# A change to a kernel

A Trainium2 kernel in raw Bass. Each change is traced through the code before it is run; then its result is given, and at the end why.

## The inputs

From the reference program:

~~~python
kernel_name = 'mk_rec_standalone_d1_rec_r8_3c8f42'
~~~

The reference program's inputs, by name, type and shape:

~~~text
r_dense: float32 [2048, 13]
r_sparse_idx: int32 [2048, 26]
L0_rec_emb: float32 [26, 12500, 64]
L0_rec_Wb0: float32 [13, 512]
L0_rec_bb0: float32 [512]
L0_rec_Wb1: float32 [512, 256]
L0_rec_bb1: float32 [256]
L0_rec_Wb2: float32 [256, 64]
L0_rec_bb2: float32 [64]
L0_rec_Wt0: float32 [415, 512]
L0_rec_bt0: float32 [512]
L0_rec_Wt1: float32 [512, 256]
L0_rec_bt1: float32 [256]
L0_rec_Wt2: float32 [256, 1]
L0_rec_bt2: float32 [1]
~~~

## The kernel

This version passes the check below. Lines that stand in the diff are not repeated here, as marked.

~~~python
from contextlib import ExitStack
import concourse.bass as bass
from concourse import mybir
import numpy as np
ALU = mybir.AluOpType
# ... lines 6 to 11 stand in the diff
VOCAB = 12500
DIM = 64
DENSE = 13
B0, B1 = 512, 256
T0, T1 = 512, 256
STEP = 2 * P
STEPS = BATCH // STEP
CHUNK = 4 * P
CHUNKS = BATCH // CHUNK
FIRST_CHUNKS = CHUNKS // 2
VECS = TABLES + 1
DSLOT = TABLES
SLOTS = 32
DELTAS = (VECS - 1) // 2
WRAP = VECS + DELTAS
PAIR_TILES = 3
PAIR_ROWS = DELTAS * VECS // PAIR_TILES
D_ROWS = DIM + 1
# ... lines 30 to 40 stand in the diff
    for delta in range(1, DELTAS + 1):
        for i in range(VECS):
            j = (i + delta) % VECS
            hi, lo = max(i, j), min(i, j)
            tile, row = divmod((delta - 1) * VECS + i, PAIR_ROWS)
            order[tile, row] = DIM + hi * (hi - 1) // 2 + lo
# ... lines 47 to 54 stand in the diff
        def ps(name, shape):
            return ctx.enter_context(nc.psum_tensor(name, shape, F32))
        def sem(name):
            return ctx.enter_context(nc.semaphore(name))
        wb0_sb = sb("wb0_sb", [DENSE, B0])
        wb1_sb = sb("wb1_sb", [P, B0 // P, B1])
        wb2_sb = sb("wb2_sb", [P, B1 // P, DIM])
        wt0_sb = sb("wt0_sb", [P, PAIR_TILES + 1, T0])
        wt1_sb = sb("wt1_sb", [P, T0 // P, T1])
        bb0_sb = sb("bb0_sb", [P, B0 // P])
        bb1_sb = sb("bb1_sb", [P, B1 // P])
        bb2_sb = sb("bb2_sb", [DIM, 1])
        bt1_sb = sb("bt1_sb", [1, T1])
        wt2_sb = sb("wt2_sb", [P, T1])
        bt2_sb = sb("bt2_sb", [P, 1])
        ident = sb("ident", [P, P])
        ones = sb("ones", [P, P])
        idx_raw = sb("idx_raw", [P, STEPS * STEP_COLS], I32)
        idx_neg = sb("idx_neg", [P, STEPS * STEP_COLS], I32)
# ... lines 74 to 79 stand in the diff
        d_all = sb("d_all", [DIM, BATCH])
        d_t = sb("d_t", [D_ROWS, 2, P])
        rows = sb("rows", [P, TABLES, 2 * DIM])
        vecs_st = sb("vecs_st", [P, P, SLOTS])
        vecs_mv = sb("vecs_mv", [P, P, 2, VECS])
        gram_s = [sb(f"gram_s{u}", [P, WRAP * SLOTS]) for u in range(2)]
        feat = sb("feat", [P, 2, DELTAS * VECS])
        feat_t = sb("feat_t", [PAIR_ROWS, 2, PAIR_TILES, P])
        ht0_t = sb("ht0_t", [P, T0 // P, P])
        ht1_w = sb("ht1_w", [P, T1])
        logits = sb("logits", [P, 2 * STEPS])
        probs = sb("probs", [P, 2 * STEPS])
        ps_turn = [ps(f"ps_turn{b}", [P, 4, P]) for b in range(2)]
        ps_gram = ps("ps_gram", [P, 2, 512])
        ps_feat = [ps(f"ps_feat{u}", [P, 4, P]) for u in range(2)]
        ps_t0 = ps("ps_t0", [P, 512])
        ps_t1 = ps("ps_t1", [P, 512])
        idx_loaded = sem("idx_loaded")
        idx_rest_loaded = sem("idx_rest_loaded")
        bottom_loaded = sem("bottom_loaded")
        top_loaded = sem("top_loaded")
        base_ready = sem("base_ready")
        filled = sem("filled")
        table_ready = sem("table_ready")
        ident_ready = sem("ident_ready")
        pads_ready = sem("pads_ready")
        idx_done = sem("idx_done")
        head_staged = sem("head_staged")
        rest_staged = sem("rest_staged")
        gathers_begun = sem("gathers_begun")
# ... lines 110 to 121 stand in the diff
        d_copied = sem("d_copied")
        vecs_act = sem("vecs_act")
        vecs_dve = sem("vecs_dve")
        gram_summed = sem("gram_summed")
# ... lines 126 to 135 stand in the diff
        out_stored = sem("out_stored")
        ps_b0 = [ps_gram[:, 0, :], ps_gram[:, 1, :], ps_feat[0][:, :, :].rearrange("p a c -> p (a c)"),
                 ps_feat[1][:, :, :].rearrange("p a c -> p (a c)")]
        ps_b2 = ps_turn[0][0:DIM, :, :].rearrange("p a c -> p (a c)")
        def top_0_blocks(u, side):
            if side == 0:
                return ps_t0[:, 0:2 * P].rearrange("p (m c) -> p m c", m=2)
            return ps_feat[u][:, 0:2, :]
        def turned_rows(r):
            first, n = RUNS[r]
            bank = ps_turn[r % 2]
            yield vecs_st[:, :, first:first + n].rearrange("p c t -> p t c"), bank[:, 0:n, :]
            for h in range(2):
                part = slice(DIM * h, DIM * (h + 1))
                yield vecs_mv[part, :, h, first:first + n].rearrange("p c t -> p t c"), bank[part, 0:n, :]
        def unit_products(n):
            return ps_gram[:, :, 0:HALF * VECS].rearrange("p b (c v) -> p v b c", v=VECS)[:, 0:n]
        def turned_half(h, r):
            first, n = RUNS[r]
# ... lines 155 to 181 stand in the diff
                pool.wait_ge(rows_turned, i * NR + hi)
                pool.sem_inc(gathers_begun, 1)
            def gather(t, h, landed):
                c = 2 * t + h
                nc.gpsimd.indirect_dma_start(
                    rows[:, t, h * DIM:(h + 1) * DIM], None, emb_rows,
                    bass.IndirectOffsetOnAxis(idx_step[:, c:c + 1], 0)).then_inc(landed, 16)
            with pool.Fori(0, STEPS - 1) as i:
# ... lines 190 to 197 stand in the diff
                for staged, lo, hi in parts:
# ... lines 199 to 206 stand in the diff
            def bottom_0(c):
                for m in range(B0 // P):
# ... lines 209 to 216 stand in the diff
                                                  hb0[:, k, :], start=(k == 0), stop=(k == B0 // P - 1))
# ... lines 218 to 255 stand in the diff
                for b in range(2):
                    for g in range(HALF // 2):
                        for v in range(4):
                            c = 64 * u + 16 * v + b * (HALF // 2) + g
                            summed = nc.tensor.matmul(
                                ps_gram[32 * v:32 * v + 32, b, g * 2 * VECS:(g + 1) * 2 * VECS],
                                vecs_st[:, c, :], vecs_mv[:, c, :, :].rearrange("p h t -> p (h t)"),
                                start=True, stop=True)
# ... lines 264 to 271 stand in the diff
                    pe.wait_ge(gram_turned, i * 4 + 2)
                part = slice(DIM * h, DIM * (h + 1))
                for u in range(2):
                    for g in range(HALF):
                        for v in range(4):
                            c = 64 * u + 16 * v + g
                            summed = nc.tensor.matmul(
                                ps_gram[32 * v:32 * v + 32, u, g * VECS:(g + 1) * VECS],
                                vecs_st[part, c, :], vecs_st[part, c, 0:VECS],
                                start=True, stop=True, tile_position=(DIM * h, 32 * v))
                summed.then_inc(gram_summed, 1)
            def turn_feat(i, u):
                pe.wait_ge(feat_packed, i * 2 + u + 1)
                for k in range(PAIR_TILES):
                    turned = nc.tensor.transpose(ps_feat[u][0:PAIR_ROWS, k, :],
                                                 feat[:, u, k * PAIR_ROWS:(k + 1) * PAIR_ROWS], ident[:, :])
                turned.then_inc(feat_turned, 1)
            def top_0_d(i, u, m):
# ... lines 290 to 296 stand in the diff
                for k in range(PAIR_TILES):
                    summed = nc.tensor.matmul(top_0_blocks(u, m // 2)[:, m % 2, :],
                                              wt0_sb[0:PAIR_ROWS, k, m * P:(m + 1) * P],
                                              feat_t[:, u, k, :], start=False, stop=(k == PAIR_TILES - 1))
                if m % 2 == 1:
                    summed.then_inc(t0_summed, 1)
            def top_0(i, u, blocks=range(T0 // P), begun=False):
                for m in blocks:
# ... lines 305 to 311 stand in the diff
                    pe.wait_ge(logit_ready, i * 2 + 1)
                nc.tensor.matmul(ps_t1[:, 0:T1], ones[0:1, :], bt1_sb[:, :], start=True, stop=False)
# ... lines 314 to 322 stand in the diff
            def top_1(i, u):
                top_1_bias(i, u)
                top_1_sum(i, u)
            def first_step():
                for c in range(FIRST_CHUNKS, CHUNKS):
                    pe.wait_ge(d_ready, c)
                    turn(0, 2 * (c - FIRST_CHUNKS))
                    turn(0, 2 * (c - FIRST_CHUNKS) + 1)
                    bottom_12(c, last=(c == CHUNKS - 1))
                pe.wait_ge(d_ready, CHUNKS)
                for r in range(2 * (CHUNKS - FIRST_CHUNKS), NR):
                    turn(0, r)
                gram(0, 0)
                gram(0, 1)
                turn_feat(0, 0)
                turn_feat(0, 1)
            def land(i, turn_run):
                turn_run(0)
                top_0(i - 1, 0)
                turn_run(1)
                turn_run(2)
                top_1(i - 1, 0)
                top_0(i - 1, 1)
                turn_run(3)
                turn_run(4)
                top_1(i - 1, 1)
                turn_run(5)
                turn_run(6)
            def step(i):
                land(i, lambda r: turn(i, r))
                gram(i, 0)
                gram(i, 1)
                turn_feat(i, 0)
                turn_feat(i, 1)
            def last_step():
                i = STEPS - 1
                land(i, lambda r: turn_last(0, r))
                gram_last(0)
                turn_last(1, 0)
                turn_feat(i, 0)
                for r in range(1, NR - 3):
                    turn_last(1, r)
                top_0(i, 0, blocks=range(0, 2))
                turn_last(1, NR - 3)
                top_0(i, 0, blocks=range(2, 4))
                top_1_bias(i, 0)
                turn_last(1, NR - 2)
                top_1_sum(i, 0)
                turn_last(1, NR - 1)
                gram_last(1)
                top_0_d(i, 1, 0)
                top_1_bias(i, 1)
                turn_feat(i, 1)
                top_0(i, 1, begun=True)
                top_1_sum(i, 1)
            pe.wait_ge(bottom_loaded, 16 * BOTTOM_LOADS)
            bottom_0(0)
            with pe.Fori(0, FIRST_CHUNKS) as c:
                bottom_12(c)
            pe.wait_ge(ident_ready, 1)
            first_step()
            pe.wait_ge(top_loaded, 16 * 5)
            with pe.Fori(1, STEPS - 1) as i:
                step(i)
# ... lines 387 to 474 stand in the diff
                spread_last(1, 3)
                relu_top(i, 0)
                spread_last(1, 5)
                pack(i, 1)
                move_feat(i, 1)
                relu_top(i, 1)
            act.dma_start(x_t[:, :], x).then_inc(bottom_loaded, 16)
            act.dma_start(bb0_sb[:, :], bb0).then_inc(bottom_loaded, 16)
            act.dma_start(bb1_sb[:, :], bb1).then_inc(bottom_loaded, 16)
            act.dma_start(bb2_sb[:, :], bb2).then_inc(bottom_loaded, 16)
            act.dma_start(bt1_sb[:, :], bt1).then_inc(top_loaded, 16)
            act.dma_start(wt2_sb[:, :], wt2.partition_broadcast(P)).then_inc(top_loaded, 16)
# ... lines 487 to 501 stand in the diff
            act.wait_ge(table_ready, 1)
            nc.scalar.activation(probs[:, :], logits[:, :], ACT.Sigmoid, bias=bt2_sb[:, 0:1]).then_inc(probs_ready, 1)
        @block.vector
# ... lines 505 to 524 stand in the diff
                    moved = nc.vector.tensor_copy(to, source)
                moved.then_inc(vecs_dve, 1)
            def spread_last(h, r):
                dve.wait_ge(rows_turned, (STEPS + h) * NR + r + 1)
                nc.vector.tensor_copy(*turned_half(h, r)).then_inc(vecs_dve, 1)
            def turn_gram(i, u):
                dve.wait_ge(gram_summed, i * 2 + u + 1)
# ... lines 532 to 540 stand in the diff
                                               op0=ALU.max, op1=ALU.mult,
# ... lines 542 to 583 stand in the diff
                raw, neg = idx_raw[:, lo:hi], idx_neg[:, lo:hi]
                dve.wait_ge((idx_loaded, idx_rest_loaded)[n], 16)
                nc.vector.tensor_scalar(neg, raw, 0, VOCAB, ALU.is_lt, ALU.mult).then_inc(idx_done, 1)
                dve.wait_ge(idx_done, n * 3 + 1)
                nc.vector.scalar_tensor_tensor(out=raw, in0=raw, scalar=VOCAB - 1, in1=neg,
                                               op0=ALU.min, op1=ALU.add).then_inc(idx_done, 1)
                dve.wait_ge(idx_done, n * 3 + 2)
                if n == 0:
                    dve.wait_ge(base_ready, 1)
                    for to, staged, a, b in ((idx_step, head_staged, 0, HEAD_COLS), (idx_step, rest_staged, HEAD_COLS, hi)):
                        nc.vector.scalar_tensor_tensor(out=to[:, a:b], in0=raw[:, a:b], scalar=0, in1=idx_base[:, a:b],
# ... lines 595 to 600 stand in the diff
            dve.wait_ge(bottom_loaded, 16 * BOTTOM_LOADS)
            bottom_0(0)
            with dve.Fori(0, FIRST_CHUNKS) as c:
                bottom_12(c)
# ... lines 605 to 610 stand in the diff
def kernel(**inputs):
    import concourse.bacc as bacc
    from concourse.bass_utils import run_bass_kernel_spmd as run
    def get(name):
        return np.ascontiguousarray(inputs[name])
    wt0_rows = np.concatenate([get("L0_rec_Wt0"), get("L0_rec_bt0").reshape(1, T0),
                               np.zeros((1, T0), np.float32)])
    def by_step(a, axes, last_axes):
        most = a.reshape(4, 16, 2, STEPS, 2, -1).transpose(axes)
# ... lines 620 to 628 stand in the diff
        "wb1": get("L0_rec_Wb1"),
        "bb1": np.ascontiguousarray(get("L0_rec_bb1").reshape(B1 // P, P).T),
        "wb2": get("L0_rec_Wb2"),
        "bb2": get("L0_rec_bb2").reshape(DIM, 1),
        "wt0": wt0_rows[top_row_order()],
        "wt1": get("L0_rec_Wt1"),
        "bt1": get("L0_rec_bt1").reshape(1, T1),
        "wt2": get("L0_rec_Wt2").reshape(T1),
        "bt2": get("L0_rec_bt2").reshape(1),
    }
    nc = bacc.Bacc("TRN2", target_bir_lowering=False, num_devices=1)
    args = [nc.dram_tensor("in_" + name, a.shape, mybir.dt.from_np(a.dtype), kind="ExternalInput").ap()
            for name, a in arrays.items()]
    out = nc.dram_tensor("out_0", (BATCH,), F32, kind="ExternalOutput").ap()
    build(nc, *args, out)
    result = run(nc, [{"in_" + name: a for name, a in arrays.items()}], core_ids=[0])
    return result.results[0]["out_0"]
~~~

## The check

Each version is built for the chip and then run in the instruction-level simulator with its race detector on. The run must end, and the outputs must be finite and agree with the reference within bounds. A version can fail by a data race, a semaphore race, a deadlock, NaN or inf, wrong values, a read of memory that it has not written, or a refusal by the build. The simulator fills memory that was never written with NaN and refuses most reads of bytes that still belong to an earlier tile. The race detector takes semaphore waits and drains, with what follows from them, as order. Queue order serves between TensorE's matmuls and transposes, except in the row-tile case below; on another engine it does not order a compute instruction's write after an earlier compute instruction's read, whatever the distance. It also counts as data races, when nothing orders them, two engines on one PSUM bank and 32-partition quadrant, reads included; two matmuls from different row tiles of one tiling mode into one bank and quadrant; and two Pool instructions in which different Q7 cores both read or both write the same 16 partitions, the cores being counted from each operand's start partition. A wait on an engine's compute instruction covers its earlier compute instructions. Most reads of SBUF or PSUM bytes last written under another tensor's name are refused, padding included.

## Change 1, to the kernel above

~~~diff
--- before.py
+++ after.py
@@ -6,6 +6,7 @@
 ACT = mybir.ActivationFunctionType
 F32 = mybir.dt.float32
 I32 = mybir.dt.int32
+U8 = mybir.dt.uint8
 P = 128
 BATCH = 2048
 TABLES = 26
@@ -30,11 +31,14 @@
 BOTTOM_LOADS = 7
 RUNS = [(t, min(4, TABLES - t)) for t in range(0, TABLES, 4)]
 NR = len(RUNS)
-ACT_RUNS = (NR + 1) // 2
-DVE_RUNS = NR // 2
+FETCHED = TABLES - 1
+GATHERED = [min(n, FETCHED - t) for t, n in RUNS]
 HEAD = 4
 HEAD_COLS = 2 * RUNS[HEAD][0]
-STEP_COLS = 2 * TABLES
+STEP_COLS = 2 * FETCHED
+ROW_BYTES = 4 * DIM
+PARTS = 4
+PART = P // PARTS
 HALF = 16
 def top_row_order():
     order = np.full((PAIR_TILES + 1, P), DIM + DELTAS * VECS + 1, np.int64)
@@ -47,8 +51,9 @@
     order[PAIR_TILES, 0:DIM] = np.arange(DIM)
     order[PAIR_TILES, DIM] = DIM + DELTAS * VECS
     return order
-def build(nc, x, idx, emb, wb0, bb0, wb1, bb1, wb2, bb2, wt0, wt1, bt1, wt2, bt2, out):
+def build(nc, x, idx, fetch_idx, emb, wb0, bb0, wb1, bb1, wb2, bb2, wt0, wt1, bt1, wt2, bt2, out):
     emb_rows = emb.rearrange("t v d -> (t v) d")
+    emb_bytes = emb.rearrange("t v d -> (t v d)").bitcast(U8)
     with ExitStack() as ctx:
         def sb(name, shape, dt=F32):
             return ctx.enter_context(nc.sbuf_tensor(name, shape, dt))
@@ -74,6 +79,10 @@
         idx_base = sb("idx_base", [P, STEPS * STEP_COLS], I32)
         idx_row = sb("idx_row", [P, STEPS * STEP_COLS], I32)
         idx_step = sb("idx_step", [P, STEP_COLS], I32)
+        fetch_raw = sb("fetch_raw", [2 * PARTS, STEPS * PART], I32)
+        fetch_neg = sb("fetch_neg", [2 * PARTS, STEPS * PART], I32)
+        fetch_at = sb("fetch_at", [2 * PARTS, STEPS * PART], I32)
+        fetched = sb("fetched", [P, 2, 2 * DIM])
         x_t = sb("x_t", [DENSE, BATCH])
         hb0 = sb("hb0", [P, B0 // P, CHUNK])
         hb1 = sb("hb1", [P, B1 // P, CHUNK])
@@ -110,12 +119,14 @@
         rows_landed = [sem(f"rows_landed{r}") for r in range(NR)]
         rows_landed_last = [[sem(f"rows_landed_last{h}_{r}") for r in range(NR)] for h in range(2)]
         rows_turned = sem("rows_turned")
+        fetch_idx_loaded = sem("fetch_idx_loaded")
+        fetch_done = sem("fetch_done")
+        fetch_landed = [[sem(f"fetch_landed{h}_{q}") for q in range(PARTS)] for h in range(2)]
+        fetched_moved = sem("fetched_moved")
         b0_summed = sem("b0_summed")
-        b0_act = sem("b0_act")
-        b0_dve = sem("b0_dve")
+        b0_relu = sem("b0_relu")
         b1_summed = sem("b1_summed")
-        b1_act = sem("b1_act")
-        b1_dve = sem("b1_dve")
+        b1_relu = sem("b1_relu")
         b2_summed = sem("b2_summed")
         d_ready = sem("d_ready")
         d_placed = sem("d_placed")
@@ -126,10 +137,10 @@
         gram_turned = sem("gram_turned")
         feat_packed = sem("feat_packed")
         feat_turned = sem("feat_turned")
-        feat_act = sem("feat_act")
+        feat_moved = sem("feat_moved")
         t0_summed = sem("t0_summed")
-        t0_act = sem("t0_act")
-        t0_dve = sem("t0_dve")
+        t0_low = sem("t0_low")
+        t0_high = sem("t0_high")
         t1_summed = sem("t1_summed")
         logit_ready = sem("logit_ready")
         probs_ready = sem("probs_ready")
@@ -155,27 +166,49 @@
             part = slice(DIM * h, DIM * (h + 1))
             return (vecs_st[part, :, first:first + n].rearrange("p c t -> p t c"),
                     ps_turn[(h * NR + r) % 2][part, 0:n, :])
+        def load_places(engine, h, q, i):
+            _, places = nc.values_load_multi_w_load_instructions(
+                fetch_at[h * PARTS + q:h * PARTS + q + 1, bass.ds(i * PART, PART)], engines=(engine,),
+                min_val=0, max_val=(TABLES * VOCAB - 1) * ROW_BYTES,
+                skip_runtime_bounds_check_because="the indices were clamped to their table on the chip")
+            return places
+        def landing(side, h, p):
+            return fetched[p:p + 1, side, h * DIM:(h + 1) * DIM].bitcast(U8)
+        def unrolled_pairs(u):
+            return (feat[:, u, :].rearrange("p (e i) -> p e i", e=DELTAS),
+                    bass.AP(gram_s[u], SLOTS, [[WRAP * SLOTS, P], [SLOTS, DELTAS], [SLOTS + 1, VECS]]))
         block = ctx.enter_context(nc.Block())
         @block.sync
         def _(sp):
             sp.dma_start(idx_raw[:, 0:STEP_COLS], idx[:, 0:STEP_COLS]).then_inc(idx_loaded, 16)
+            sp.dma_start(fetch_raw[:, :], fetch_idx).then_inc(fetch_idx_loaded, 16)
             sp.dma_start(idx_raw[:, STEP_COLS:], idx[:, STEP_COLS:]).then_inc(idx_rest_loaded, 16)
             sp.dma_start(wb0_sb[:, :], wb0).then_inc(bottom_loaded, 16)
             sp.dma_start(wb1_sb[:, :, :], wb1.rearrange("(k p) n -> p k n", p=P)).then_inc(bottom_loaded, 16)
             sp.dma_start(wb2_sb[:, :, :], wb2.rearrange("(k p) n -> p k n", p=P)).then_inc(bottom_loaded, 16)
             sp.dma_start(wt0_sb[:, :, :], wt0.rearrange("k p n -> p k n")).then_inc(top_loaded, 16)
             sp.dma_start(wt1_sb[:, :, :], wt1.rearrange("(k p) n -> p k n", p=P)).then_inc(top_loaded, 16)
+            sp.wait_ge(fetch_done, 4)
+            with sp.Fori(0, STEPS // 2) as k:
+                for side in range(2):
+                    sp.wait_ge(fetched_moved, k * 2 + (side + 1))
+                    for q in range(PARTS):
+                        places = load_places(mybir.EngineType.SP, 0, q, k * 2 + side)
+                        for j in range(PART):
+                            sp.dma_start(landing(side, 0, q * PART + j), emb_bytes[bass.ds(places[j], ROW_BYTES)])\
+                                .then_inc(fetch_landed[0][q], 16)
             sp.wait_ge(probs_ready, 1)
             sp.dma_start(out.rearrange("(p n) -> p n", p=P), probs[:, :]).then_inc(out_stored, 16)
             sp.wait_ge(out_stored, 16)
         @block.gpsimd
         def _(pool):
-            nc.gpsimd.iota(idx_base[:, :], [[0, STEPS], [VOCAB, TABLES], [0, 2]], base=0,
+            nc.gpsimd.iota(idx_base[:, :], [[0, STEPS], [VOCAB, FETCHED], [0, 2]], base=0,
                            channel_multiplier=0).then_inc(base_ready, 1)
             pool.wait_ge(filled, 1)
             nc.gpsimd.affine_select(out=ident[:, :], in_=ones[:, :], pattern=[[-1, P]], compare_op=ALU.is_equal,
                                     fill=0.0, base=0, channel_multiplier=1).then_inc(ident_ready, 1)
             pool.sem_inc(rows_turned, NR)
+            pool.sem_inc(fetched_moved, 2)
             parts = ((head_staged, 0, HEAD // 2), (head_staged, HEAD // 2, HEAD), (rest_staged, HEAD, NR))
             def begin(i, staged, hi):
                 pool.wait_ge(staged, i + 1)
@@ -190,8 +223,8 @@
                 for staged, lo, hi in parts:
                     begin(i, staged, hi)
                     for r in range(lo, hi):
-                        first, n = RUNS[r]
-                        for t in range(first, first + n):
+                        first = RUNS[r][0]
+                        for t in range(first, first + GATHERED[r]):
                             for h in range(2):
                                 gather(t, h, rows_landed[r])
             for h in range(2):
@@ -199,8 +232,8 @@
                     if h == 0:
                         begin(STEPS - 1, staged, hi)
                     for r in range(lo, hi):
-                        first, n = RUNS[r]
-                        for t in range(first, first + n):
+                        first = RUNS[r][0]
+                        for t in range(first, first + GATHERED[r]):
                             gather(t, h, rows_landed_last[h][r])
         @block.tensor
         def _(pe):
@@ -209,8 +242,7 @@
                     nc.tensor.matmul(ps_b0[m], wb0_sb[:, m * P:(m + 1) * P], x_t[:, bass.ds(c * CHUNK, CHUNK)],
                                      start=True, stop=True).then_inc(b0_summed, 1)
             def bottom_12(c, last=False):
-                pe.wait_ge(b0_act, c + 1)
-                pe.wait_ge(b0_dve, c + 1)
+                pe.wait_ge(b0_relu, c + 1)
                 for m in range(B1 // P):
                     for k in range(B0 // P):
                         summed = nc.tensor.matmul((ps_t0, ps_t1)[m][:, :], wb1_sb[:, k, m * P:(m + 1) * P],
@@ -218,38 +250,38 @@
                     summed.then_inc(b1_summed, 1)
                 if not last:
                     bottom_0(c + 1)
-                pe.wait_ge(b1_act, c + 1)
-                pe.wait_ge(b1_dve, c + 1)
+                pe.wait_ge(b1_relu, c + 1)
                 for k in range(B1 // P):
                     summed = nc.tensor.matmul(ps_b2, wb2_sb[:, k, :], hb1[:, k, :],
                                               start=(k == 0), stop=(k == B1 // P - 1))
                 summed.then_inc(b2_summed, 1)
             def turn(i, r):
                 first, n = RUNS[r]
-                pe.wait_ge(rows_landed[r], (i + 1) * (32 * n))
-                if r >= 2 and r % 2 == 0:
-                    pe.wait_ge(vecs_act, i * ACT_RUNS + r // 2)
-                if r >= 2 and r % 2 == 1:
-                    pe.wait_ge(vecs_dve, i * DVE_RUNS + r // 2)
+                pe.wait_ge(rows_landed[r], (i + 1) * (32 * GATHERED[r]))
+                if r == NR - 1:
+                    pe.wait_ge(fetched_moved, i + 3)
+                if r >= 2:
+                    pe.wait_ge(vecs_dve, i * NR + (r - 1))
                 for j in range(n):
                     turned = nc.tensor.transpose(ps_turn[r % 2][:, j, :], rows[:, first + j, :], ident[:, :])
                 turned.then_inc(rows_turned, 1)
             def turn_last(h, r):
                 first, n = RUNS[r]
                 k = h * NR + r
-                pe.wait_ge(rows_landed_last[h][r], 16 * n)
+                pe.wait_ge(rows_landed_last[h][r], 16 * GATHERED[r])
+                if r == NR - 1:
+                    pe.wait_ge(fetched_moved, STEPS + 2)
                 if k >= 2 and k % 2 == 0:
-                    pe.wait_ge(vecs_act, (STEPS - 1) * ACT_RUNS + k // 2)
+                    pe.wait_ge(vecs_act, k // 2)
                 if k >= 2 and k % 2 == 1:
-                    pe.wait_ge(vecs_dve, (STEPS - 1) * DVE_RUNS + k // 2)
+                    pe.wait_ge(vecs_dve, (STEPS - 1) * NR + k // 2)
                 cols = DIM * (h + 1)
                 for j in range(n):
                     turned = nc.tensor.transpose(ps_turn[k % 2][0:cols, j, :], rows[:, first + j, 0:cols], ident[:, :])
                 turned.then_inc(rows_turned, 1)
             def gram(i, u):
                 if u == 0:
-                    pe.wait_ge(vecs_act, (i + 1) * ACT_RUNS)
-                    pe.wait_ge(vecs_dve, (i + 1) * DVE_RUNS)
+                    pe.wait_ge(vecs_dve, (i + 1) * NR)
                     pe.wait_ge(d_placed, i + 1)
                 else:
                     pe.wait_ge(gram_turned, i * 4 + 2)
@@ -264,8 +296,8 @@
                 summed.then_inc(gram_summed, 1)
             def gram_last(h):
                 i = STEPS - 1
-                pe.wait_ge(vecs_act, i * ACT_RUNS + (NR * (h + 1) + 1) // 2)
-                pe.wait_ge(vecs_dve, i * DVE_RUNS + NR * (h + 1) // 2)
+                pe.wait_ge(vecs_act, (NR * (h + 1) + 1) // 2)
+                pe.wait_ge(vecs_dve, i * NR + NR * (h + 1) // 2)
                 if h == 0:
                     pe.wait_ge(d_placed, STEPS)
                 else:
@@ -290,7 +322,7 @@
                 if m == 0 and u == 0:
                     pe.wait_ge(d_copied, i + 1)
                 if m == 0 and u == 1:
-                    pe.wait_ge(t0_act, i * 2 + 1)
+                    pe.wait_ge(t0_low, i * 2 + 1)
                 nc.tensor.matmul(top_0_blocks(u, m // 2)[:, m % 2, :], wt0_sb[0:D_ROWS, PAIR_TILES, m * P:(m + 1) * P],
                                  d_t[:, u, :], start=True, stop=False)
             def top_0_pairs(i, u, m):
@@ -305,7 +337,7 @@
                     if m > 0 or not begun:
                         top_0_d(i, u, m)
                     if m == 0:
-                        pe.wait_ge(feat_act, i * 2 + u + 1)
+                        pe.wait_ge(feat_moved, i * 2 + u + 1)
                     top_0_pairs(i, u, m)
             def top_1_bias(i, u):
                 if u == 1:
@@ -314,9 +346,9 @@
             def top_1_sum(i, u):
                 for k in range(T0 // P):
                     if k == 0:
-                        pe.wait_ge(t0_act, i * 2 + u + 1)
+                        pe.wait_ge(t0_low, i * 2 + u + 1)
                     if k == 2:
-                        pe.wait_ge(t0_dve, i * 2 + u + 1)
+                        pe.wait_ge(t0_high, i * 2 + u + 1)
                     summed = nc.tensor.matmul(ps_t1[:, 0:T1], ht0_t[:, k, :], wt1_sb[:, k, :],
                                               start=False, stop=(k == T0 // P - 1))
                 summed.then_inc(t1_summed, 1)
@@ -387,88 +419,41 @@
             last_step()
         @block.scalar
         def _(act):
-            def bottom_0(c):
-                for m in range(2):
-                    act.wait_ge(b0_summed, c * 4 + m + 1)
-                    moved = nc.scalar.activation(hb0[:, m, :], ps_b0[m], ACT.Relu, bias=bb0_sb[:, m:m + 1])
-                moved.then_inc(b0_act, 1)
-            def bottom_12(c, last=False):
-                act.wait_ge(b1_summed, c * 2 + 1)
-                nc.scalar.activation(hb1[:, 0, :], ps_t0[:, :], ACT.Relu, bias=bb1_sb[:, 0:1]).then_inc(b1_act, 1)
-                if not last:
-                    bottom_0(c + 1)
-                act.wait_ge(b2_summed, c + 1)
-                nc.scalar.activation(d_all[:, bass.ds(c * CHUNK, CHUNK)], ps_b2, ACT.Relu,
-                                     bias=bb2_sb[:, 0:1]).then_inc(d_ready, 1)
-            def place_d(i, last=False):
+            def place_d_last():
                 for h in range(2):
-                    d = d_all[:, bass.ds(i * STEP + h * P, P)]
-                    part = slice(DIM * h, DIM * (h + 1))
-                    placed = nc.scalar.activation(vecs_st[part, :, DSLOT], d, ACT.Copy)
-                    if not last:
-                        placed = nc.scalar.activation(vecs_mv[part, :, h, DSLOT], d, ACT.Copy)
+                    placed = nc.scalar.activation(vecs_st[DIM * h:DIM * (h + 1), :, DSLOT],
+                                                  d_all[:, bass.ds((STEPS - 1) * STEP + h * P, P)], ACT.Copy)
                 placed.then_inc(d_placed, 1)
-            def spread(i, r):
-                act.wait_ge(rows_turned, i * NR + r + 1 + NR)
-                for to, source in turned_rows(r):
-                    moved = nc.scalar.activation(to, source, ACT.Copy)
-                moved.then_inc(vecs_act, 1)
             def spread_last(h, r):
                 act.wait_ge(rows_turned, (STEPS + h) * NR + r + 1)
                 nc.scalar.activation(*turned_half(h, r), ACT.Copy).then_inc(vecs_act, 1)
-            def copy_d(i, last=False):
-                d = d_all[:, bass.ds(i * STEP, STEP)]
-                if last:
-                    for h in range(2):
-                        copied = nc.scalar.activation(
-                            d_t[0:DIM, h, :].rearrange("d (v u g) -> d v u g", v=4, u=2),
-                            d[:, h * P:(h + 1) * P].rearrange("d (u v g) -> d v u g", u=2, v=4), ACT.Copy)
-                else:
-                    copied = nc.scalar.activation(d_t[0:DIM, :, :].rearrange("d u (c h) -> d u c h", h=2),
-                                                  d.rearrange("d (h u c) -> d u c h", h=2, u=2), ACT.Copy)
+            def copy_d_last():
+                d = d_all[:, bass.ds((STEPS - 1) * STEP, STEP)]
+                for h in range(2):
+                    copied = nc.scalar.activation(
+                        d_t[0:DIM, h, :].rearrange("d (v u g) -> d v u g", v=4, u=2),
+                        d[:, h * P:(h + 1) * P].rearrange("d (u v g) -> d v u g", u=2, v=4), ACT.Copy)
                 copied.then_inc(d_copied, 1)
             def pack(i, u):
                 act.wait_ge(gram_turned, i * 4 + 2 * u + 2)
-                nc.scalar.activation(feat[:, u, :].rearrange("p (e i) -> p e i", e=DELTAS),
-                                     bass.AP(gram_s[u], SLOTS, [[WRAP * SLOTS, P], [SLOTS, DELTAS], [SLOTS + 1, VECS]]),
-                                     ACT.Copy).then_inc(feat_packed, 1)
+                nc.scalar.activation(*unrolled_pairs(u), ACT.Copy).then_inc(feat_packed, 1)
             def move_feat(i, u):
                 act.wait_ge(feat_turned, i * 2 + u + 1)
                 nc.scalar.activation(feat_t[:, u, :, :], ps_feat[u][0:PAIR_ROWS, 0:PAIR_TILES, :],
-                                     ACT.Copy).then_inc(feat_act, 1)
+                                     ACT.Copy).then_inc(feat_moved, 1)
             def relu_top(i, u):
                 act.wait_ge(t0_summed, i * 4 + 2 * u + 1)
-                nc.scalar.activation(ht0_t[:, 0:2, :], top_0_blocks(u, 0), ACT.Relu).then_inc(t0_act, 1)
-            def land(i, spread_run, last=False):
-                spread_run(0)
-                place_d(i, last)
-                relu_top(i - 1, 0)
-                spread_run(2)
-                relu_top(i - 1, 1)
-                spread_run(4)
-                copy_d(i, last)
-                spread_run(6)
-            def pair_rows(i):
-                pack(i, 0)
-                move_feat(i, 0)
-                pack(i, 1)
-                move_feat(i, 1)
-            def first_step():
-                act.wait_ge(d_ready, FIRST_CHUNKS)
-                spread(0, 0)
-                place_d(0)
-                copy_d(0)
-                for c in range(FIRST_CHUNKS, CHUNKS):
-                    bottom_12(c, last=(c == CHUNKS - 1))
-                    spread(0, 2 * (c - FIRST_CHUNKS) + 2)
-                spread(0, 6)
-                pair_rows(0)
-            def step(i):
-                land(i, lambda r: spread(i, r))
-                pair_rows(i)
+                nc.scalar.activation(ht0_t[:, 0:2, :], top_0_blocks(u, 0), ACT.Relu).then_inc(t0_low, 1)
             def last_step():
                 i = STEPS - 1
-                land(i, lambda r: spread_last(0, r), last=True)
+                spread_last(0, 0)
+                place_d_last()
+                relu_top(i - 1, 0)
+                spread_last(0, 2)
+                relu_top(i - 1, 1)
+                spread_last(0, 4)
+                copy_d_last()
+                spread_last(0, 6)
                 pack(i, 0)
                 move_feat(i, 0)
                 spread_last(1, 1)
@@ -487,15 +472,17 @@
             act.dma_start(bt2_sb[:, :], bt2.partition_broadcast(P)).then_inc(top_loaded, 16)
             act.wait_ge(filled, 1)
             nc.scalar.activation(probs[:, 0:1], ones[:, 0:1], ACT.Sigmoid).then_inc(table_ready, 1)
-            act.wait_ge(bottom_loaded, 16 * BOTTOM_LOADS)
+            act.wait_ge(fetch_done, 4)
+            with act.Fori(0, STEPS // 2) as k:
+                for side in range(2):
+                    act.wait_ge(fetched_moved, k * 2 + (side + 1))
+                    for q in range(PARTS):
+                        places = load_places(mybir.EngineType.Activation, 1, q, k * 2 + side)
+                        for j in range(PART):
+                            act.dma_start(landing(side, 1, q * PART + j), emb_bytes[bass.ds(places[j], ROW_BYTES)])\
+                                .then_inc(fetch_landed[1][q], 16)
+            act.wait_ge(d_ready, CHUNKS)
             act.wait_ge(pads_ready, 3)
-            bottom_0(0)
-            with act.Fori(0, FIRST_CHUNKS) as c:
-                bottom_12(c)
-            first_step()
-            act.wait_ge(d_ready, CHUNKS)
-            with act.Fori(1, STEPS - 1) as i:
-                step(i)
             last_step()
             act.wait_ge(top_loaded, 16 * 5)
             act.wait_ge(logit_ready, 2 * STEPS)
@@ -505,20 +492,44 @@
         def _(dve):
             def stage(i, staged, lo, hi, runs):
                 for r in runs:
-                    dve.wait_ge(rows_landed[r], (i + 1) * (32 * RUNS[r][1]))
+                    dve.wait_ge(rows_landed[r], (i + 1) * (32 * GATHERED[r]))
                 nc.vector.tensor_copy(idx_step[:, lo:hi], idx_row[:, bass.ds(i * STEP_COLS + (STEP_COLS + lo), hi - lo)])\
                     .then_inc(staged, 1)
             def bottom_0(c):
-                for m in range(2, 4):
+                for m in range(B0 // P):
                     dve.wait_ge(b0_summed, c * 4 + m + 1)
                     moved = nc.vector.tensor_scalar(hb0[:, m, :], ps_b0[m], bb0_sb[:, m:m + 1], 0.0, ALU.add, ALU.max)
-                moved.then_inc(b0_dve, 1)
+                moved.then_inc(b0_relu, 1)
             def bottom_12(c, last=False):
-                dve.wait_ge(b1_summed, c * 2 + 2)
-                nc.vector.tensor_scalar(hb1[:, 1, :], ps_t1[:, :], bb1_sb[:, 1:2], 0.0,
-                                        ALU.add, ALU.max).then_inc(b1_dve, 1)
+                for m in range(B1 // P):
+                    dve.wait_ge(b1_summed, c * 2 + m + 1)
+                    moved = nc.vector.tensor_scalar(hb1[:, m, :], (ps_t0, ps_t1)[m][:, :], bb1_sb[:, m:m + 1], 0.0,
+                                                    ALU.add, ALU.max)
+                moved.then_inc(b1_relu, 1)
                 if not last:
                     bottom_0(c + 1)
+                dve.wait_ge(b2_summed, c + 1)
+                nc.vector.tensor_scalar(d_all[:, bass.ds(c * CHUNK, CHUNK)], ps_b2, bb2_sb[:, 0:1], 0.0,
+                                        ALU.add, ALU.max).then_inc(d_ready, 1)
+            def place_d(i):
+                for h in range(2):
+                    d = d_all[:, bass.ds(i * STEP + h * P, P)]
+                    part = slice(DIM * h, DIM * (h + 1))
+                    nc.vector.tensor_copy(vecs_st[part, :, DSLOT], d)
+                    placed = nc.vector.tensor_copy(vecs_mv[part, :, h, DSLOT], d)
+                placed.then_inc(d_placed, 1)
+            def copy_d(i):
+                d = d_all[:, bass.ds(i * STEP, STEP)]
+                nc.vector.tensor_copy(d_t[0:DIM, :, :].rearrange("d u (c h) -> d u c h", h=2),
+                                      d.rearrange("d (h u c) -> d u c h", h=2, u=2)).then_inc(d_copied, 1)
+            def move_fetched(i):
+                for h in range(2):
+                    for q in range(PARTS):
+                        dve.wait_ge(fetch_landed[h][q], (i + 1) * (16 * PART))
+                dve.wait_ge(rows_turned, i * NR + NR)
+                side = i % 2
+                nc.vector.tensor_copy(rows[:, FETCHED, :], fetched[:, bass.ds(side, 1), :].rearrange("p a c -> p (a c)"))\
+                    .then_inc(fetched_moved, 1)
             def spread(i, r):
                 dve.wait_ge(rows_turned, i * NR + r + 1 + NR)
                 for to, source in turned_rows(r):
@@ -532,9 +543,19 @@
                 nc.vector.transpose(gram_s[u][:, 0:VECS * SLOTS], unit_products(VECS)).then_inc(gram_turned, 1)
                 nc.vector.transpose(gram_s[u][:, VECS * SLOTS:WRAP * SLOTS], unit_products(DELTAS))\
                     .then_inc(gram_turned, 1)
-            def relu_top(i, u):
+            def pack(i, u):
+                dve.wait_ge(gram_turned, i * 4 + 2 * u + 2)
+                nc.vector.tensor_copy(*unrolled_pairs(u)).then_inc(feat_packed, 1)
+            def move_feat(i, u):
+                dve.wait_ge(feat_turned, i * 2 + u + 1)
+                nc.vector.tensor_copy(feat_t[:, u, :, :], ps_feat[u][0:PAIR_ROWS, 0:PAIR_TILES, :])\
+                    .then_inc(feat_moved, 1)
+            def relu_low(i, u):
+                dve.wait_ge(t0_summed, i * 4 + 2 * u + 1)
+                nc.vector.tensor_scalar(ht0_t[:, 0:2, :], top_0_blocks(u, 0), 0.0, None, ALU.max).then_inc(t0_low, 1)
+            def relu_high(i, u):
                 dve.wait_ge(t0_summed, i * 4 + 2 * u + 2)
-                nc.vector.tensor_scalar(ht0_t[:, 2:4, :], top_0_blocks(u, 1), 0.0, None, ALU.max).then_inc(t0_dve, 1)
+                nc.vector.tensor_scalar(ht0_t[:, 2:4, :], top_0_blocks(u, 1), 0.0, None, ALU.max).then_inc(t0_high, 1)
             def logit(i, u):
                 dve.wait_ge(t1_summed, i * 2 + u + 1)
                 nc.vector.scalar_tensor_tensor(out=ht1_w[:, :], in0=ps_t1[:, 0:T1], scalar=0.0, in1=wt2_sb[:, :],
@@ -542,42 +563,66 @@
                                                accum_out=logits[:, bass.ds(i * 2 + u, 1)]).then_inc(logit_ready, 1)
             def stage_head(i):
                 stage(i, head_staged, 0, HEAD_COLS, range(HEAD))
-            def land(i, spread_run, head=None):
-                spread_run(1)
-                relu_top(i - 1, 0)
-                logit(i - 1, 0)
-                spread_run(3)
-                if head:
-                    head()
-                relu_top(i - 1, 1)
-                logit(i - 1, 1)
-                spread_run(5)
             def products(i):
                 turn_gram(i, 0)
+                pack(i, 0)
+                turn_gram(i, 1)
+                move_feat(i, 0)
+                pack(i, 1)
                 stage(i, rest_staged, HEAD_COLS, STEP_COLS, range(HEAD, NR))
-                turn_gram(i, 1)
+                move_feat(i, 1)
             def first_step():
+                dve.wait_ge(d_ready, FIRST_CHUNKS)
+                spread(0, 0)
                 spread(0, 1)
+                place_d(0)
+                copy_d(0)
                 stage_head(0)
                 for c in range(FIRST_CHUNKS, CHUNKS):
                     bottom_12(c, last=(c == CHUNKS - 1))
+                    spread(0, 2 * (c - FIRST_CHUNKS) + 2)
                     spread(0, 2 * (c - FIRST_CHUNKS) + 3)
+                move_fetched(0)
+                spread(0, NR - 1)
                 products(0)
             def step(i):
-                land(i, lambda r: spread(i, r), lambda: stage_head(i))
+                spread(i, 0)
+                place_d(i)
+                relu_low(i - 1, 0)
+                relu_high(i - 1, 0)
+                spread(i, 1)
+                spread(i, 2)
+                logit(i - 1, 0)
+                relu_low(i - 1, 1)
+                relu_high(i - 1, 1)
+                spread(i, 3)
+                stage_head(i)
+                spread(i, 4)
+                logit(i - 1, 1)
+                copy_d(i)
+                move_fetched(i)
+                spread(i, 5)
+                spread(i, 6)
                 products(i)
             def last_step():
                 i = STEPS - 1
-                land(i, lambda r: spread_last(0, r))
+                spread_last(0, 1)
+                relu_high(i - 1, 0)
+                logit(i - 1, 0)
+                spread_last(0, 3)
+                relu_high(i - 1, 1)
+                logit(i - 1, 1)
+                move_fetched(i)
+                spread_last(0, 5)
                 turn_gram(i, 0)
                 spread_last(1, 0)
                 spread_last(1, 2)
                 spread_last(1, 4)
-                relu_top(i, 0)
+                relu_high(i, 0)
                 spread_last(1, 6)
                 logit(i, 0)
                 turn_gram(i, 1)
-                relu_top(i, 1)
+                relu_high(i, 1)
                 logit(i, 1)
             nc.vector.memset(ones[:, :], 1.0).then_inc(filled, 1)
             for n, (lo, hi) in enumerate(((0, STEP_COLS), (STEP_COLS, STEPS * STEP_COLS))):
@@ -595,6 +640,17 @@
                                                        op0=ALU.max, op1=ALU.add).then_inc(staged, 1)
                 nc.vector.scalar_tensor_tensor(out=idx_row[:, lo:hi], in0=raw, scalar=0, in1=idx_base[:, lo:hi],
                                                op0=ALU.max, op1=ALU.add).then_inc(idx_done, 1)
+                if n == 0:
+                    raw, neg, at = fetch_raw[:, :], fetch_neg[:, :], fetch_at[:, :]
+                    dve.wait_ge(fetch_idx_loaded, 16)
+                    nc.vector.tensor_scalar(neg, raw, 0, VOCAB, ALU.is_lt, ALU.mult).then_inc(fetch_done, 1)
+                    dve.wait_ge(fetch_done, 1)
+                    nc.vector.scalar_tensor_tensor(out=raw, in0=raw, scalar=VOCAB - 1, in1=neg,
+                                                   op0=ALU.min, op1=ALU.add).then_inc(fetch_done, 1)
+                    dve.wait_ge(fetch_done, 2)
+                    nc.vector.tensor_scalar(neg, raw, 0, FETCHED * VOCAB, ALU.max, ALU.add).then_inc(fetch_done, 1)
+                    dve.wait_ge(fetch_done, 3)
+                    nc.vector.tensor_scalar(at, neg, ROW_BYTES, None, ALU.mult).then_inc(fetch_done, 1)
             nc.vector.memset(vecs_mv[:, :, :, :], 0.0).then_inc(pads_ready, 1)
             nc.vector.memset(vecs_st[:, :, VECS:SLOTS], 0.0).then_inc(pads_ready, 1)
             nc.vector.memset(d_t[DIM:D_ROWS, :, :], 1.0).then_inc(pads_ready, 1)
@@ -605,6 +661,7 @@
             dve.wait_ge(top_loaded, 16 * 5)
             dve.wait_ge(pads_ready, 3)
             first_step()
+            dve.wait_ge(d_ready, CHUNKS)
             with dve.Fori(1, STEPS - 1) as i:
                 step(i)
             last_step()
@@ -620,9 +677,12 @@
         last = a.reshape(4, 2, 16, STEPS, 2, -1).transpose(last_axes)
         at = axes.index(3)
         return np.concatenate([most.take(range(STEPS - 1), at), last.take([STEPS - 1], at)], at)
+    idx = by_step(get("r_sparse_idx"), (4, 0, 1, 3, 5, 2), (1, 0, 2, 3, 5, 4)).reshape(P, STEPS, TABLES, 2)
     arrays = {
         "x": by_step(get("r_dense"), (5, 3, 2, 4, 0, 1), (5, 3, 4, 1, 0, 2)).reshape(DENSE, BATCH),
-        "idx": by_step(get("r_sparse_idx"), (4, 0, 1, 3, 5, 2), (1, 0, 2, 3, 5, 4)).reshape(P, STEPS * STEP_COLS),
+        "idx": np.ascontiguousarray(idx[:, :, 0:FETCHED, :]).reshape(P, STEPS * STEP_COLS),
+        "fetch_idx": np.ascontiguousarray(idx[:, :, FETCHED, :].reshape(PARTS, PART, STEPS, 2).transpose(3, 0, 2, 1))
+                       .reshape(2 * PARTS, STEPS * PART),
         "emb": get("L0_rec_emb"),
         "wb0": get("L0_rec_Wb0"),
         "bb0": np.ascontiguousarray(get("L0_rec_bb0").reshape(B0 // P, P).T),
~~~

### Trace

1. The hunks, in order.
- Constants: adds `U8`, `FETCHED = 25`, `GATHERED`, `STEP_COLS = 50`, `ROW_BYTES = 256`, `PARTS = 4`, `PART = 32`.
- `build` signature: adds `fetch_idx` and the byte view `emb_bytes`.
- SBUF: adds `fetch_raw`, `fetch_neg`, `fetch_at` ([8, 256] int32) and `fetched` ([128, 2, 128] fp32).
- Semaphores: adds `fetch_idx_loaded`, `fetch_done`, eight `fetch_landed[h][q]` and `fetched_moved`; merges the act/dve pairs.
- Helpers: `load_places`, `landing`, `unrolled_pairs`.
- Sync: one index load and a loop of row DMAs for h = 0.
- Pool: iota over 25 tables, `sem_inc(fetched_moved, 2)`, gathers cut to `GATHERED[r]`.
- PE: waits renamed and recounted; run 6 also waits on `fetched_moved`.
- ACT: loses all steps but the last, gains the row DMAs for h = 1.
- DVE: takes ACT's work for steps 0 to 6, adds `move_fetched` and the address arithmetic.
- Host: table 25's indices split off into `fetch_idx`.

2. Addresses. SP loads `fetch_raw`, and DVE waits for `fetch_idx_loaded` 16. Its four instructions are chained by `fetch_done` 1, 2, 3, so each in-place write follows the earlier read. The largest row is 324999, below 2^24, and times 256 it stays exact in fp32 because 256 is a power of two. The greatest place is 83,199,744, and 256 more bytes end exactly at 26·12500·256. SP and ACT wait for `fetch_done` 4 before reading `fetch_at`. The addresses close as correct. Part q, row j lands at partition 32q + j, which matches the host's `reshape(PARTS, PART, STEPS, 2)`.

3. Gather counts. `RUNS[6]` is (24, 2) and `GATHERED[6]` is 1, so each step puts 32 on `rows_landed[6]`. `turn` waits for `(i + 1) * (32 * GATHERED[r])`, and `stage` uses the same figure. A step's gathers begin only after `staged`, and `stage` first waits for the whole previous step's landing. So two steps never feed one `rows_landed[r]` together. Closed.

4. Buffer reuse of `fetched`. Pool gives `fetched_moved` 2 at the start. Step s waits for s + 1: steps 0 and 1 pass on Pool's 2; step 2 waits for 3, which is `move_fetched(0)`; step 7 waits for 8, which is `move_fetched(5)`. Step 2 writes side 0 after side 0 was read. The memory is safe against overwriting.

5. Use of `rows[:, 25, :]`. `move_fetched(i)` waits `rows_turned` at 7i + 7. For i = 0 that is Pool's 7; for i = 1 it is 14, so `turn(0, 6)` has read the row. `turn(i, 6)` waits `fetched_moved` at i + 3, which is after move i. In the last step `turn_last(·, 6)` waits for 10 = 2 + 8. Closed by those waits.

6. What does the wait for landing prove? The lines are `dve.wait_ge(fetch_landed[h][q], (i + 1) * (16 * PART))` and, in the loops, `.then_inc(fetch_landed[0][q], 16)` and `.then_inc(fetch_landed[1][q], 16)`. One semaphore serves both sides. For h = 0, q = 0, step 0 issues 32 DMAs worth 512, then step 1 issues 32 more worth 512. By step 4, step 1 needs only `fetched_moved` 2, which Pool already gave; nothing in step 0's landing holds it back.

7. Step 0 on that semaphore: DVE waits for 512. The count can be made of 31 finished DMAs of step 0 (496) and one finished DMA of step 1 (16), or of partial engine increments from both steps. The tensor copy would then read a row of side 0 that has not landed. Does queue order on SP prevent it? The Trainium skill's page on DMA says that completion is not FIFO per issuing engine, and that two DMAs in flight sharing a semaphore let a wait pass early; it asks for one semaphore per in-flight slot. Splitting by h and q does not separate the sides. The suspicion stands.

8. A middle trip: i = 3 waits for 2048. Steps 0 to 2 contributed 1536 certainly, since their moves waited. Step 4 is released by `fetched_moved` 5, which is `move_fetched(2)`, before `move_fetched(3)` waits. So 512 due from step 3 can again be supplied by step 4. At i = 7 the wait is for 4096, the full total of eight steps, and no later increment exists; that one is sound. Waits 0 to 6 are all ambiguous.

9. Does another wait repair it? `move_fetched` next waits on `rows_turned`, which says nothing of the row DMAs. The four `q` waits and two `h` waits name separate semaphores, each with the same mix. No line separates step 1's increments from step 0's wait.

10. Deadlock. In `step(i)` PE's `turn(i, 2)` needs `spread(i, 0)`, and DVE runs that first. `top_0(i - 1, 0)` needs `copy_d(i - 1)`, done a step earlier. `turn(i, 6)` needs `move_fetched(i)`, which DVE reaches after `spread(i, 4)`; its own waits need only step i - 1's turns. In `products`, `turn_gram(i, 1)` waits for PE's `gram(i, 1)`, which needs `gram_turned` 4i + 2, already given. ACT's loop needs moves up to 5 before `last_step`. No cycle is found.

11. PSUM on the first step. `ps_b2` lies in `ps_turn[0]`; PE's `bottom_12(2)` waits `b1_relu` 3, which DVE issues after `spread(0, 0)`, so the bank has been read. At c = 3, `b1_relu` 4 comes after `spread(0, 2)`. `turn(0, 2)` also waits for `d_ready` 3, so DVE has finished reading `ps_b2`. Closed.

12. Hand-over to ACT. `turn_last(0, 0)` follows `gram(6, ·)`, which waits `vecs_dve` 49. Then k = 2 waits `vecs_act` 1 and k = 3 waits `vecs_dve` 50, matching who reads each bank. `place_d_last` follows a step-7 turn, so PE's step-6 grams are past. Closed. How many registers 32 loaded places may take, and whether a [1, 256] target accepts a [256] source, the Trainium skill does not say; no fault is rested on that.

13. Forecast. The certain fault is the shared landing semaphore: at `move_fetched(0)` the wait for 512 can be met by step 1's increments as well as step 0's, on every build of this code. The possible stale read of `fetched` is its consequence, so a semaphore race should be reported first.

Verdict before the run: it fails with a semaphore race (chance of passing: 10 in 100).

### Result

The version failed with a semaphore race.

~~~text
SemaphoreRace: SP (I-557) increments semaphore 137:fetch_landed0_0 from 512 to 528 and is not ordered after DVE (I-3262)'s wait for it >= 512, which can be met by SP (I-142) (incremented it to 16), SP (I-143) (incremented it to 32), SP (I-144) (incremented it to 48), SP (I-145) (incremented it to 64), SP (I-146) (incremented it to 80), SP (I-147) (incremented it to 96), SP (I-148) (incremented it to 112), SP (I-149) (incremented it to 128), SP (I-150) (incremented it to 144), SP (I-151) (incremented it to 160), SP (I-152) (incremented it to 176), SP (I-153) (incremented it to 192), SP (I-154) (incremented it to 208), SP (I-155) (incremented it to 224), SP (I-156) (incremented it to 240), SP (I-157) (incremented it to 256), SP (I-158) (incremented it to 272), SP (I-159) (incremented it to 288), SP (I-160) (incremented it to 304), SP (I-161) (incremented it to 320), SP (I-162) (incremented
~~~

## Trying a fix

Steps 6 and 7 found it: `fetch_landed0_0` reaches 512 by step 0's 32 DMAs, and SP (I-557), raising it to 528, is step 1's first, unordered with DVE (I-3262). The message is cut. Each side of `fetched` needs its own semaphores for every h and q.

~~~diff
--- before.py
+++ after.py
@@ -122,5 +122,5 @@
         fetch_idx_loaded = sem("fetch_idx_loaded")
         fetch_done = sem("fetch_done")
-        fetch_landed = [[sem(f"fetch_landed{h}_{q}") for q in range(PARTS)] for h in range(2)]
+        fetch_landed = [[[sem(f"fetch_landed{s}_{h}_{q}") for q in range(PARTS)] for h in range(2)] for s in range(2)]
         fetched_moved = sem("fetched_moved")
         b0_summed = sem("b0_summed")
@@ -197,5 +197,5 @@
                         for j in range(PART):
                             sp.dma_start(landing(side, 0, q * PART + j), emb_bytes[bass.ds(places[j], ROW_BYTES)])\
-                                .then_inc(fetch_landed[0][q], 16)
+                                .then_inc(fetch_landed[side][0][q], 16)
             sp.wait_ge(probs_ready, 1)
             sp.dma_start(out.rearrange("(p n) -> p n", p=P), probs[:, :]).then_inc(out_stored, 16)
@@ -481,5 +481,5 @@
                         for j in range(PART):
                             act.dma_start(landing(side, 1, q * PART + j), emb_bytes[bass.ds(places[j], ROW_BYTES)])\
-                                .then_inc(fetch_landed[1][q], 16)
+                                .then_inc(fetch_landed[side][1][q], 16)
             act.wait_ge(d_ready, CHUNKS)
             act.wait_ge(pads_ready, 3)
@@ -523,8 +523,11 @@
                 nc.vector.tensor_copy(d_t[0:DIM, :, :].rearrange("d u (c h) -> d u c h", h=2),
                                       d.rearrange("d (h u c) -> d u c h", h=2, u=2)).then_inc(d_copied, 1)
-            def move_fetched(i):
-                for h in range(2):
-                    for q in range(PARTS):
-                        dve.wait_ge(fetch_landed[h][q], (i + 1) * (16 * PART))
+            def move_fetched(i, sides=2):
+                for s in range(sides):
+                    n = i + (1 - s)
+                    landed = (n + n % 2) * (8 * PART)
+                    for h in range(2):
+                        for q in range(PARTS):
+                            dve.wait_ge(fetch_landed[s][h][q], landed)
                 dve.wait_ge(rows_turned, i * NR + NR)
                 side = i % 2
@@ -583,5 +586,5 @@
                     spread(0, 2 * (c - FIRST_CHUNKS) + 2)
                     spread(0, 2 * (c - FIRST_CHUNKS) + 3)
-                move_fetched(0)
+                move_fetched(0, sides=1)
                 spread(0, NR - 1)
                 products(0)
~~~

At move i, side 0 owes 512, 512, 1024, 1024 and so on, side 1 owes 0, 512, 512, 1024; both end at 2048. Step s + 2 increments a side's semaphore only after `move_fetched(s)` waited for its total, so a repeated wait on the other side is safe too. Step 0 skips side 1. Eight more semaphores should fit. The remaining risks are a register wait holding a remainder and a race hidden behind the first. Chance of passing: 82 in 100.

The patched version passed the check.

The run confirms that no race is reported once the sides are apart, and that a register wait holding a remainder builds; it was not run on a chip. The patch cures the fault and keeps both steps in flight. It costs eight semaphores and, in every move but the first, doubled landing waits, half of them repeats. A cut of Pool's `sem_inc(fetched_moved, 2)` to 1, with PE's counts lowered too, would also serve, but would give up the overlap.

## Why change 1 failed

An increment that a wait for at least a count did not count, and that is large enough to stand in for one that it counted, must be ordered after the wait, or after the increments that the wait counted; here both sides of `fetched` share one semaphore and Pool's credit of two lets step 1's DMAs start at once, so neither holds. The rule is that of the check's race detector. Before the change table 25 came, in every step but the last, by Pool's gathers on `rows_landed[6]`, and `stage` waited for their landing before `rest_staged` let the next step's begin.

A chip could be harmed: the DMA page of the Trainium skill reports stale reads on trn2 when two DMAs in flight share a semaphore. This kernel on a chip: not run.

The trace in hindsight. Steps 6 and 7 decided it, and they hold.

Step 8, "Steps 0 to 2 contributed 1536 certainly, since their moves waited", is false: move 2's 1536 can itself include step 3's increments, since step 3 needs only `fetched_moved` 4, given by move 1.

Step 3, "the whole previous step's landing", is false: `stage_head` waits for runs 0 to 3 and the rest stage for runs 4 to 6. Each run is still covered. Its "each step puts 32 on `rows_landed[6]`" is false for the last step, whose gathers put 16 on each of the two `rows_landed_last[h][6]`.

Step 1, "merges the act/dve pairs", holds for b0 and b1 only; `t0_act` and `t0_dve` are renamed and the `vecs` pair stays.

Step 1's "takes ACT's work for steps 0 to 6" is not exact: step 6's `relu_top(i - 1, u)` stays on ACT, in `last_step`.

Step 10's "its own waits need only step i - 1's turns" is false: `move_fetched(i)` also waits for the eight `fetch_landed` semaphores. Inside the loops of SP and ACT, step i's row DMAs wait only for `fetched_moved` i + 1, given by move i - 2 or by Pool, so there is still no cycle.

Step 12's open doubts on registers and the [1, 256] target stopped neither the failing version nor the patched version.

To carry over. When DMAs fill a double buffer, check whether the free-slot credit lets the next slot's DMAs start before the wait on this slot's semaphore; if so, give the two slots separate landing semaphores, or order the next slot's DMAs after that wait or after the landings that it counts.
